# A change to a kernel

A Trainium2 kernel in Tile for eight cores. Each change is traced through the code before it is run; then its result is given, and at the end why.

## The inputs

From the reference program:

~~~python
kernel_name = 'mk_cond_resid_d2_seqx_r4_f5b6bb'
~~~

The reference program's inputs, by name, type and shape, before any split over the cores:

~~~text
x: bfloat16 [16, 256, 256]
cond_1024: bfloat16 [16, 256]
L0_cond_Wx: bfloat16 [256, 1024]
L0_cond_Wh: bfloat16 [256, 1024]
L0_cond_b: bfloat16 [1024]
L1_cond_base_up: bfloat16 [256, 256]
L1_cond_base_down: bfloat16 [256, 256]
L1_cond_ln_gamma: bfloat16 [256]
L1_cond_ln_beta: bfloat16 [256]
L1_cond_W1: bfloat16 [256, 256]
L1_cond_bias1: bfloat16 [256]
L1_cond_W2: bfloat16 [256, 8192]
L1_cond_bias2: bfloat16 [8192]
~~~

## The kernel

This version passes the check below.

~~~python
from concourse import mybir
import concourse.bass as bass
from concourse.masks import make_identity
F = mybir.dt.float32
BF = mybir.dt.bfloat16
AF = mybir.ActivationFunctionType
ALU = mybir.AluOpType
ET = mybir.EngineType
T = 256
RING = 160
CH = 32
L1_CHUNKS = [(0, 128), (128, 64), (192, 32), (224, 16), (240, 16)]
SEND = {"PE": 31, "ACT": 26, "DVE": 28, "POOL": 27}
RECV = {"PE": 29, "ACT": 8, "DVE": 7, "POOL": 35}
INF = 1 << 60
def input_shard_spec():
    m = ("core_a", "core_b", "hbm")
    return {"x": (m, None, None), "cond_1024": (m, None)}
class Op:
    def __init__(self, eng, hold, lat, deps, emit, prio=(0, 0), fill=False, t0=0, opens=None, closes=None, bank=None, window=None, after=()):
        self.eng, self.hold, self.lat = eng, hold, lat
        self.deps = [d for d in deps if d is not None]
        self.after = [d for d in after if d is not None]
        self.emit, self.prio, self.fill = emit, prio, fill
        self.opens, self.closes, self.bank, self.window = opens, closes, bank, window
        self.ready = t0
        self.users = []
        self.start = None
def schedule(ops):
    for n, o in enumerate(ops):
        o.seq, o.ndep = n, len(o.deps) + len(o.after)
        for d in o.deps:
            d.users.append((o, True))
        for d in o.after:
            d.users.append((o, False))
    queue = {e: [] for e in ("PE", "ACT", "DVE", "POOL")}
    free = {e: 0 for e in queue}
    bank_free = {}
    for o in ops:
        if o.ndep == 0:
            queue[o.eng].append(o)
    order, now, left = [], 0, len(ops)
    def bank_ok(o):
        if o.bank is None:
            return True
        b = bank_free.get(o.bank, 0)
        return b <= now and (o.window is None or b == 0 or now <= b + o.window)
    while left:
        progressed = False
        for e, q in queue.items():
            if free[e] > now or not q:
                continue
            best, nxt = None, INF
            for o in q:
                if not o.fill:
                    if o.ready <= now:
                        if best is None or (o.prio, o.seq) < (best.prio, best.seq):
                            best = o
                    else:
                        nxt = min(nxt, o.ready)
            if best is None:
                for o in q:
                    if o.fill and o.ready <= now and now + o.hold <= nxt + 5 and bank_ok(o):
                        if best is None or (o.prio, o.seq) < (best.prio, best.seq):
                            best = o
            if best is None:
                continue
            o = best
            q.remove(o)
            o.start = now
            free[e] = now + o.hold
            order.append(o)
            left -= 1
            progressed = True
            if o.opens is not None:
                bank_free[o.opens] = INF
            if o.closes is not None:
                bank_free[o.closes] = now + o.lat + 60
            for u, data in o.users:
                u.ndep -= 1
                r = now + o.hold if not data or u.eng == e == "PE" else now + o.lat + SEND[e] + RECV[u.eng]
                u.ready = max(u.ready, r)
                if u.ndep == 0:
                    queue[u.eng].append(u)
        if progressed:
            continue
        c = []
        for e, q in queue.items():
            if q and free[e] > now:
                c.append(free[e])
            for o in q:
                if o.ready > now:
                    c.append(o.ready)
        for b in bank_free.values():
            if now < b < INF:
                c.append(b)
        if not c:
            assert any(o.window for q in queue.values() for o in q), "schedule is stuck"
            for q in queue.values():
                for o in q:
                    o.window = None
            continue
        now = min(c)
    return order
def kernel(tc, ins, outs):
    nc = tc.nc
    out = outs[0]
    x, cond = ins["x"], ins["cond_1024"]
    from contextlib import ExitStack
    with ExitStack() as stack:
        sb = stack.enter_context(tc.tile_pool(name="sb", bufs=1))
        ps = stack.enter_context(tc.tile_pool(name="ps", bufs=1, space=bass.MemoryType.PSUM))
        def st(shape, dt, name):
            return sb.tile(shape, dt, name=name)
        xF = st([64, 256], BF, "xF")
        xn = [st([128, 2, 256], BF, f"xn{b}") for b in range(2)]
        wx = st([128, 2, 1024], BF, "wx")
        wh = st([128, 2, 1024], BF, "wh")
        biasm = st([128, 1024], BF, "biasm")
        condn = st([2, 256], BF, "condn")
        gam = st([2, 256], BF, "gam")
        bet = st([2, 256], BF, "bet")
        bd = st([128, 2, 256], BF, "bd")
        bu = st([128, 2, 256], BF, "bu")
        w1 = st([128, 2, 256], BF, "w1")
        b1t = st([128, 2], BF, "b1t")
        w2 = st([128, 2, 8192], BF, "w2")
        b2t = st([128, 4, 2, 8], BF, "b2t")
        ident = st([128, 128], BF, "ident")
        identh = st([128, 128], BF, "identh")
        nc.scalar.preload_act_table_set("sigmoid_and_others")
        xr = x.rearrange("s t d -> t s d")
        nc.sync.dma_start(out=xF[:], in_=x[:, 0:CH, :])
        wxr = ins["L0_cond_Wx"].rearrange("(k p) n -> p k n", p=128)
        whr = ins["L0_cond_Wh"].rearrange("(k p) n -> p k n", p=128)
        nc.scalar.dma_start(out=wx[:, :, 0:512], in_=wxr[:, :, 0:512])
        nc.sync.dma_start(out=wx[:, :, 768:1024], in_=wxr[:, :, 768:1024])
        nc.scalar.dma_start(out=wh[:, :, 0:512], in_=whr[:, :, 0:512])
        nc.sync.dma_start(out=wh[:, :, 768:1024], in_=whr[:, :, 768:1024])
        nc.scalar.dma_start(out=wx[:, :, 512:768], in_=wxr[:, :, 512:768])
        nc.sync.dma_start(out=wh[:, :, 512:768], in_=whr[:, :, 512:768])
        nc.vector.memset(biasm[:].bitcast(F), 0.0)
        nc.gpsimd.dma_start(out=condn[:], in_=cond[:, :])
        make_identity(nc, ident[:])
        nc.gpsimd.dma_start(out=biasm[0:1, :], in_=ins["L0_cond_b"][:].unsqueeze(0))
        for b in range(2):
            nc.sync.dma_start(out=xn[b][:], in_=xr[b * 128:(b + 1) * 128])
        nc.gpsimd.dma_start(out=gam[:], in_=ins["L1_cond_ln_gamma"][:].unsqueeze(0).to_broadcast([2, 256]))
        nc.gpsimd.dma_start(out=bet[:], in_=ins["L1_cond_ln_beta"][:].unsqueeze(0).to_broadcast([2, 256]))
        nc.sync.dma_start(out=w1[:], in_=ins["L1_cond_W1"].rearrange("(k p) n -> p k n", p=128))
        nc.gpsimd.dma_start(out=b1t[:], in_=ins["L1_cond_bias1"].rearrange("(h p) -> p h", p=128))
        nc.sync.dma_start(out=bd[:], in_=ins["L1_cond_base_down"].rearrange("(k p) n -> p k n", p=128))
        nc.sync.dma_start(out=bu[:], in_=ins["L1_cond_base_up"].rearrange("(k p) n -> p k n", p=128))
        w2r = ins["L1_cond_W2"].rearrange("(k p) n -> p k n", p=128)
        for q in range(4):
            nc.sync.dma_start(out=w2[:, :, q * 2048:(q + 1) * 2048], in_=w2r[:, :, q * 2048:(q + 1) * 2048])
        nc.sync.dma_start(out=b2t[:], in_=ins["L1_cond_bias2"].rearrange("(w h p r) -> p w h r", w=4, h=2, p=128))
        mov2 = st([128, CH], BF, "mov2")
        mov4 = st([128, CH], BF, "mov4")
        nc.vector.memset(mov2[:], 2.0)
        nc.vector.memset(mov4[:], 4.0)
        xF2 = st([128, 2, 2 * CH], BF, "xF2")
        xF4 = st([128, 2, 2 * CH], BF, "xF4")
        xT2 = [[st([128, T], BF, f"xT2{s}{k}") for k in range(2)] for s in range(2)]
        xT4 = [[st([128, T], BF, f"xT4{s}{k}") for k in range(2)] for s in range(2)]
        h0g = st([128, 2, 2], BF, "h0g")
        hT = [[st([128, T + 1], BF, f"hT{s}{k}") for k in range(2)] for s in range(2)]
        whg = st([128, 2, 256], BF, "whg")
        GT = [[[st([128, 6], F, f"g{s}{k}{p}") for p in range(2)] for k in range(2)] for s in range(2)]
        TO = [st([128, 2], F, f"to{s}") for s in range(2)]
        JK = [[st([128, 4], F, f"jk{s}{k}") for k in range(2)] for s in range(2)]
        z = [[ps.tile([128, 512], F, name=f"z{s}{k}") for k in range(2)] for s in range(2)]
        zo = ps.tile([128, 512], F, name="zo")
        pL = ps.tile([128, 512], F, name="pL")
        pM, pP = pL[:, 0:256], pL[:, 256:512]
        pT = [ps.tile([128, 512], F, name=f"pT{k}") for k in range(2)]
        yT = [[st([128, T], BF, f"yT{s}{k}") for k in range(2)] for s in range(2)]
        gl = [[st([128, T], BF, f"gl{s}{k}") for k in range(2)] for s in range(2)]
        m1 = [[st([128, 256], BF, f"m1{s}{k}") for k in range(2)] for s in range(2)]
        m2 = [[st([128, 256], BF, f"m2{s}{k}") for k in range(2)] for s in range(2)]
        mine = [st([128, 2, 256], BF, f"mine{c}") for c in range(len(L1_CHUNKS))]
        every = [st([128, 8, 2, 256], BF, f"every{c}") for c in range(len(L1_CHUNKS))]
        for s in range(2):
            for k in range(2):
                for p in range(2):
                    nc.vector.memset(GT[s][k][p][:, 3:5], 1.0)
                nc.vector.memset(GT[s][k][0][:, 5:6], 0.0)
        ops = []
        def add(*a, **k):
            op = Op(*a, **k)
            ops.append(op)
            return op
        def pe(n, deps, emit, **k):
            h = max(27, n / 1.2)
            return add("PE", h, h + 133, deps, emit, **k)
        def act(n, deps, emit, psum=True, **k):
            h = (51 if psum else 93) + n * 0.833
            return add("ACT", h, h + (119 if psum else 109), deps, emit, **k)
        def dve(n, deps, emit, **k):
            h = 66 + n * 1.04
            return add("DVE", h, h + 93, deps, emit, **k)
        started = set()
        def mm(bank, o, lhsT, rhs, start=False):
            if bank is not None:
                start = bank not in started
                started.add(bank)
            nc.tensor.matmul(o, lhsT=lhsT, rhs=rhs, start=start, stop=True, skip_group_check=True)
        def wcol(g, hi):
            return {"i": 0, "f": 256, "o": 512, "g": 768}[g] + hi * 128
        xfirst = []
        for k in range(2):
            def e(k=k):
                nc.tensor.transpose(pT[k][:, 0:32].bitcast(BF), xF[:, k * 128:(k + 1) * 128], ident[0:64, 0:64])
            tr = pe(64, [], e, prio=(-9, 0), t0=2200)
            for dst, f in ((xF2, 2.0), (xF4, 4.0)):
                def e(k=k, dst=dst, f=f):
                    if k == 0:
                        nc.vector.tensor_scalar(dst[:, k, :], pT[k][:, 0:32].bitcast(BF), f, None, op0=ALU.mult)
                    else:
                        nc.scalar.mul(dst[:, k, :], pT[k][:, 0:32].bitcast(BF), f)
                xfirst.append((dve if k == 0 else act)(64, [tr], e, prio=(-9, 0)))
        xf = {(g, k): xfirst[2 * k + (1 if g == "g" else 0)] for g in "ifog" for k in range(2)}
        htr = []
        for k in range(2):
            def e(k=k):
                nc.tensor.transpose(pL[:, k:k + 1].bitcast(BF), condn[:, k * 128:(k + 1) * 128], ident[0:2, 0:2])
            htr.append(pe(2, [], e, prio=(-9, 1), t0=3400))
        h0 = {}
        for k in range(2):
            for s in range(2):
                def e(s=s, k=k):
                    nc.vector.tensor_scalar(hT[s][k][:, 0:1], pL[:, k:k + 1].bitcast(BF)[:, s:s + 1], 2.0, None, op0=ALU.mult)
                h0[(s, k)] = dve(1, htr, e, prio=(-7, s))
        def e():
            nc.vector.tensor_scalar(h0g[:].rearrange("p k s -> p (k s)"), pL[:, 0:2].bitcast(BF), 4.0, None, op0=ALU.mult)
        h0gop = dve(4, htr, e, prio=(-7, 0))
        def e():
            nc.vector.tensor_scalar(whg[:], wh[:, :, 768:1024], 2.0, None, op0=ALU.mult)
        wsc = dve(128, [], e, prio=(-5, 0), t0=4600)
        idh = dve(32, [], lambda: nc.vector.tensor_scalar(identh[:], ident[:], 0.5, None, op0=ALU.mult), prio=(-4, 0), t0=5000)
        xcopy = {}
        xlast = [h0gop] + list(h0.values())
        for b in range(2):
            for s in range(2):
                for k in range(2):
                    def e(b=b, s=s, k=k):
                        nc.tensor.transpose(pL[:, 0:64].bitcast(BF), xn[b][:, s, k * 128:(k + 1) * 128], ident[:])
                    tr = pe(128, xlast, e, prio=(-2, 0), fill=True, t0=9000)
                    def e1(b=b, s=s, k=k):
                        nc.vector.tensor_scalar(xT2[s][k][:, b * 128:(b + 1) * 128], pL[:, 0:64].bitcast(BF), 2.0, None, op0=ALU.mult)
                    xlast = [dve(128, [tr], e1, prio=(-2, 0), fill=True)]
                    for q in range(2):
                        def e2(b=b, s=s, k=k, q=q):
                            nc.scalar.mul(xT4[s][k][:, b * 128 + q * 64:b * 128 + (q + 1) * 64], pL[:, q * 32:(q + 1) * 32].bitcast(BF), 4.0)
                        xlast.append(act(64, [tr], e2, prio=(-2, 0), fill=True))
                    xcopy[(b, s, k)] = xlast
        gate_op = {}
        mul_op = {}
        step_mm = {}
        pre_ops = {}
        opend = [[], []]
        o_op = {}
        def ocols(t, n, s):
            a = (t % 128) * 4
            return zo[:, a:a + 4 * n].rearrange("p (t s m) -> p t s m", s=2, m=2)[:, :, s, :]
        def slot(t):
            return t % RING
        def prefill(c, s):
            t0 = c * CH
            blk = t0 // 128
            first = c == 0
            res = {}
            for bi in (0, 1, 2):
                bank = ("z", s, bi) if bi < 2 else "zo"
                deps0 = [] if first else xcopy[(blk, s, 0)] + xcopy[(blk, s, 1)]
                if bi < 2 and t0 >= RING:
                    def ez(s=s, bi=bi, t0=t0):
                        nc.vector.memset(z[s][bi][:, slot(t0) * 3:(slot(t0) + CH) * 3], 0.0)
                    zz = add("DVE", 7 + 3 * CH * 1.04, 90 + 3 * CH * 1.04, [gate_op[(s, bi, t0 - RING + CH - 1)]], ez, prio=(c, -1), fill=True, bank=bank, window=250)
                    deps0.append(zz)
                if bi == 2 and t0 >= 128:
                    def ez(s=s, t0=t0):
                        nc.vector.memset(ocols(t0, CH, s), 0.0)
                    deps0.append(add("DVE", 7 + 2 * CH * 1.04, 90 + 2 * CH * 1.04, [o_op[(s, t0 - 128 + CH - 1)]], ez, prio=(c, -1), fill=True, bank=bank, window=40))
                todo = [(g, bi) for g in "gif"] if bi < 2 else [("o", 0), ("o", 1)]
                lst = []
                for m, (g, hi) in enumerate(todo):
                    col = wcol(g, hi)
                    for j in range(3):
                        def e(s=s, bi=bi, m=m, g=g, col=col, j=j, t0=t0, bank=bank):
                            if bi < 2:
                                o = z[s][bi][:, slot(t0) * 3:(slot(t0) + CH) * 3].rearrange("p (t m) -> p t m", m=3)[:, :, m]
                            else:
                                o = ocols(t0, CH, s)[:, :, m]
                            if j == 0:
                                mm(bank, o, biasm[:, col:col + 128], (mov4 if g == "g" else mov2)[:])
                            else:
                                if first:
                                    xx = (xF4 if g == "g" else xF2)[:, j - 1, s * CH:(s + 1) * CH]
                                else:
                                    xx = (xT4 if g == "g" else xT2)[s][j - 1][:, t0:t0 + CH]
                                mm(bank, o, wx[:, j - 1, col:col + 128], xx)
                        if bi == 2 and not first:
                            opend[s].append((e, lst, deps0))
                            continue
                        if first:
                            lst.append(pe(CH, [] if j == 0 else [xf[(g, j - 1)]], e, prio=(-6, s), t0=3900 if j == 0 else {"g": 3500, "o": 5000}.get(g, 3100)))
                        else:
                            lst.append(pe(CH, deps0 if j == 0 else lst[-1:], e, prio=(c, 0), fill=True, bank=bank))
                res[bi] = lst
            pre_ops[(c, s)] = res
        hop = {(s, k): h0[(s, k)] for s in range(2) for k in range(2)}
        def step(t, s):
            c = t // CH
            newchunk = t % CH == 0
            grp = {0: [], 1: [], 2: []}
            for k in range(2):
                hd = [hop[(s, k)]]
                if t == 0:
                    hd.append(h0gop)
                    if s == 1:
                        hd.append(gate_op[(0, 1, 0)])
                elif t == 1:
                    hd.append(wsc)
                for hi in range(2):
                    for m, g in enumerate("gif"):
                        def e(k=k, hi=hi, m=m, g=g):
                            col = wcol(g, hi)
                            w, hh = wh[:, k, col:col + 128], hT[s][k][:, t:t + 1]
                            if g == "g":
                                if t == 0:
                                    hh = h0g[:, k, s:s + 1]
                                else:
                                    w = whg[:, k, hi * 128:(hi + 1) * 128]
                            mm(("z", s, hi), z[s][hi][:, slot(t) * 3 + m:slot(t) * 3 + m + 1], w, hh)
                        grp[hi].append(pe(1, hd + (pre_ops[(c, s)][hi] if newchunk else []), e, prio=(t, hi), opens=("z", s, hi), t0=4600 if g == "g" else 4300))
            if opend[s] and t % 2 == 0:
                e, lst, od = opend[s].pop(0)
                lst.append(pe(CH, grp[1][-1:] + lst[-1:] + od, e, prio=(t, 4)))
            for k in range(2):
                for hi in range(2):
                    def e(k=k, hi=hi):
                        col = wcol("o", hi)
                        mm("zo", ocols(t, 1, s)[:, 0, hi:hi + 1], wh[:, k, col:col + 128], hT[s][k][:, t:t + 1])
                    grp[2].append(pe(1, [hop[(s, k)], o_op.get((1 - s, t - 1 + s))] + (pre_ops[(c, s)][2] if newchunk else []), e, prio=(t, 5), opens="zo", t0=5400))
            def eo():
                nc.scalar.activation(TO[s][:], ocols(t, 1, s)[:, 0, :], AF.Tanh, scale=0.25)
            oo = o_op[(s, t)] = act(2, grp[2], eo, prio=(t, 2), closes="zo")
            p = t % 2
            for hi in range(2):
                G, GN = GT[s][hi][p], GT[s][hi][1 - p]
                def eg(hi=hi, G=G):
                    nc.scalar.activation(G[:, 0:3], z[s][hi][:, slot(t) * 3:slot(t) * 3 + 3], AF.Tanh, scale=0.25)
                g = act(3, grp[hi], eg, prio=(t, hi), closes=("z", s, hi))
                gate_op[(s, hi, t)] = g
                def et(hi=hi, G=G, GN=GN):
                    a = G[:]
                    in1 = bass.AP(a.tensor, a.offset, [list(a.ap[0]), [0, 2], [5, 2]])
                    nc.vector.tensor_tensor_reduce(
                        out=JK[s][hi][:].rearrange("p (a b) -> p a b", a=2),
                        in0=G[:, 1:5].rearrange("p (a b) -> p a b", a=2), in1=in1,
                        scale=0.5, scalar=0.0, op0=ALU.mult, op1=ALU.add, accum_out=GN[:, 5:6])
                tt = add("DVE", 81, 170, [g], et, prio=(t, hi))
                th = pT[hi][:, s:s + 1]
                def ec(hi=hi, GN=GN, th=th):
                    nc.scalar.activation(th, GN[:, 5:6], AF.Tanh)
                tcn = add("ACT", 94, 175, [tt, mul_op.get((1 - s, hi, t - 1 + s))], ec, prio=(t, -1))
                def em(hi=hi, th=th):
                    nc.vector.scalar_tensor_tensor(hT[s][hi][:, t + 1:t + 2], TO[s][:, hi:hi + 1], 1.0, th, op0=ALU.add, op1=ALU.mult)
                hop[(s, hi)] = mul_op[(s, hi, t)] = add("DVE", 72, 163, [tcn, oo], em, prio=(t, -1))
        wprio = (1, 0)
        def conditioning():
            f = dict(fill=True, prio=(1.5, 0))
            TB = 30000
            stats = st([2, 6], F, "stats")
            mv = st([2, 2], F, "mv")
            rstd = st([2, 1], F, "rstd")
            mhalf = st([2, 1], F, "mhalf")
            cnf = st([2, 256], F, "cnf")
            cnp = st([128, 256], BF, "cnp")
            cT = st([128, 2, 2], BF, "cT")
            b1f = st([128, 2], F, "b1f")
            u = st([128, 2, 2], F, "u")
            er = st([128, 2, 2], F, "er")
            hid = st([128, 2, 2], BF, "hid")
            AL = [st([128, 4, 32], BF, f"AL{h}") for h in range(2)]
            AR = [st([128, 4, 32], BF, f"AR{h}") for h in range(2)]
            LT = [st([128, 128], BF, f"LT{h}") for h in range(2)]
            RT = [st([128, 256], BF, f"RT{j}") for j in range(4)]
            nc.gpsimd.memset(mhalf[:], -0.5)
            nc.gpsimd.memset(cnp[:], 0.0)
            for h in range(2):
                nc.gpsimd.memset(AL[h][:], 0.0)
                nc.gpsimd.memset(AR[h][:], 0.0)
            for j in range(4):
                nc.gpsimd.memset(RT[j][:], 0.0)
            a = dve(256, [], lambda: nc.vector.bn_stats(out=stats[:], in_=condn[:]), t0=TB, **f)
            a = dve(6, [a], lambda: nc.vector.bn_aggr(out=mv[:], in_=stats[:]), **f)
            a = dve(1, [a], lambda: nc.vector.tensor_scalar(mv[:, 1:2], mv[:, 1:2], 1e-5, None, op0=ALU.add), **f)
            a = add("POOL", 600, 650, [a], lambda: nc.gpsimd.tensor_tensor(rstd[:], mv[:, 1:2], mhalf[:], ALU.pow))
            a = dve(256, [a], lambda: nc.vector.tensor_scalar(cnf[:], condn[:], mv[:, 0:1], rstd[:], op0=ALU.subtract, op1=ALU.mult), **f)
            a = dve(256, [a], lambda: nc.vector.tensor_tensor(cnf[:], cnf[:], gam[:], ALU.mult), **f)
            a = dve(256, [a], lambda: nc.vector.tensor_tensor(cnp[0:2, :], cnf[:], bet[:], ALU.add), **f)
            for h in range(2):
                a = pe(128, [a] + xcopy[(1, 1, 1)], lambda h=h: nc.tensor.transpose(pM[:, 0:64].bitcast(BF), cnp[:, h * 128:(h + 1) * 128], ident[:]), **f)
                a = dve(2, [a], lambda h=h: nc.vector.tensor_copy(cT[:, h, :], pM[:, 0:1].bitcast(BF)), **f)
            for ih in range(2):
                for h in range(2):
                    a = pe(2, [a], lambda ih=ih, h=h: mm(None, pM[:, ih * 2:ih * 2 + 2], w1[:, h, ih * 128:(ih + 1) * 128], cT[:, h, :], start=(h == 0)), **f)
            bb = dve(2, [], lambda: nc.vector.tensor_copy(b1f[:], b1t[:]), t0=TB, **f)
            l = []
            for ih in range(2):
                l.append(dve(2, [a, bb], lambda ih=ih: nc.vector.tensor_scalar(u[:, ih, :], pM[:, ih * 2:ih * 2 + 2], b1f[:, ih:ih + 1], None, op0=ALU.add), **f))
            a = act(4, l, lambda: nc.scalar.activation(er[:], u[:], AF.Erf, scale=0.7071067811865476), psum=False, **f)
            a = dve(4, [a], lambda: nc.vector.scalar_tensor_tensor(hid[:], er[:], 1.0, u[:], op0=ALU.add, op1=ALU.mult), **f)
            pw = pP[:, 0:128].rearrange("p (w h r s) -> p w h r s", w=4, h=2, r=8)
            for w in range(4):
                for h in range(2):
                    for r in range(8):
                        for k in range(2):
                            def e(w=w, h=h, r=r, k=k):
                                c0 = w * 2048 + h * 1024 + r
                                mm(None, pw[:, w, h, r, :], w2[:, k, c0:c0 + 1017:8], hid[:, k, :], start=(k == 0))
                            a = add("PE", 62, 200, [a], e, t0=45000, **f)
            l = []
            for s in range(2):
                for prod, (wl, wr) in enumerate(((2, 3), (1, 0))):
                    j = 2 * s + prod
                    for h in range(2):
                        for dst, w in ((AL, wl), (AR, wr)):
                            def e(dst=dst, w=w, h=h, s=s, j=j):
                                nc.vector.scalar_tensor_tensor(dst[h][:, j, 0:8], pw[:, w, h, :, s], 0.5, b2t[:, w, h, :], op0=ALU.mult, op1=ALU.add)
                            l.append(dve(8, [a], e, **f))
            for h in range(2):
                a = pe(128, l, lambda h=h: nc.tensor.transpose(pM[:, 0:64].bitcast(BF), AL[h][:].rearrange("p a b -> p (a b)"), ident[:]), **f)
                a = dve(128, [a], lambda h=h: nc.vector.tensor_copy(LT[h][:], pM[:, 0:64].bitcast(BF)), **f)
                l.append(a)
                a = pe(128, l, lambda h=h: nc.tensor.transpose(pP[:, 0:64].bitcast(BF), AR[h][:].rearrange("p a b -> p (a b)"), ident[:]), **f)
                for j in range(4):
                    a = dve(128, [a], lambda h=h, j=j: nc.vector.tensor_copy(RT[j][j * 32:j * 32 + 32, h * 128:(h + 1) * 128], pP[j * 32:j * 32 + 32, 0:64].bitcast(BF)), **f)
                l.append(a)
            last = {0: l[-1:]}
            done = {}
            n = 0
            for s in range(2):
                for prod in range(2):
                    j = 2 * s + prod
                    for h in range(2):
                        bank = pL
                        b = 0
                        a = None
                        for q in range(2):
                            cs = slice(q * 128, q * 128 + 128)
                            a = pe(128, l + last[b] + [a], lambda j=j, h=h, cs=cs, q=q: mm(None, bank[:, cs], LT[h][:], RT[j][:, cs], start=q == 0), **f)
                        if prod == 0:
                            for q in range(2):
                                cs = slice(q * 128, q * 128 + 128)
                                a = pe(128, [a], lambda h=h, cs=cs: mm(None, bank[:, cs], ident[:], bd[:, h, cs]), **f)
                        else:
                            for kh in range(2):
                                a = pe(128, [a], lambda h=h, kh=kh, bank=bank: mm(None, bank[:, kh * 128:(kh + 1) * 128], bu[:, kh, h * 128:(h + 1) * 128], ident[:]), **f)
                        dst = (m1 if prod == 0 else m2)[s][h]
                        sc = 0.5
                        src = a
                        a = dve(128, [src], lambda dst=dst, bank=bank, sc=sc: nc.vector.tensor_scalar(dst[:, 0:128], bank[:, 0:128], sc, None, op0=ALU.mult), **f)
                        q2 = [a]
                        for q in range(2, 4):
                            q2.append(act(64, [src], lambda dst=dst, bank=bank, sc=sc, q=q: nc.scalar.mul(dst[:, q * 64:(q + 1) * 64], bank[:, q * 64:(q + 1) * 64], sc), **f))
                        l = q2
                        last[b] = q2
                        done[(prod, s, h)] = q2
                        n += 1
            return done, last
        def send(ci, t0, n, ev):
            def e():
                me, ev_t = mine[ci], every[ci]
                with tc.collective(replica_groups=[list(range(8))], shared_outs=[ev_t[0:n]], sems=1) as cc:
                    (recv,) = cc.sems
                    cc.remote_dma_broadcast_einops(ev_t[0:n].rearrange("p r s k -> p r (s k)"), me[0:n].rearrange("p s k -> p (s k)"), remote_sem=recv, repeat="R p f -> S p R f")
                    cc.wait_inc(recv, 16, acquire=[ev_t[0:n]])
                nc.sync.dma_start(out=out[:, t0:t0 + n, :].rearrange("b t k -> t b k"), in_=ev_t[0:n].rearrange("p r s k -> p (r s) k"))
            add("POOL", 3000, 6000, ev, e)
        def yop(s, k, t0, t1, **f):
            def e():
                nc.vector.tensor_tensor(yT[s][k][:, t0:t1], hT[s][k][:, t0 + 1:t1 + 1], xT2[s][k][:, t0:t1], ALU.add)
            return dve(t1 - t0, [mul_op[(s, k, t1 - 1)]], e, **f)
        def l1_chunk(ci, t0, n, wdone, last):
            f = dict(fill=True, prio=(1000 + ci, 0))
            t1 = t0 + n
            E = st([128, 2, 128], F, f"erf{ci}")
            ev = []
            for s in range(2):
                ys = [yop(s, k, t0, t1, **f) for k in range(2)]
                a = None
                for lh in range(2):
                    for k in range(2):
                        def e(s=s, lh=lh, k=k):
                            mm(None, pM[:, lh * n:(lh + 1) * n], m1[s][k][:, lh * 128:(lh + 1) * 128], yT[s][k][:, t0:t1], start=(k == 0))
                        a = pe(n, [ys[k], a] + last[0] + wdone[(0, s, k)], e, **f)
                gs = []
                for lh in range(2):
                    b = []
                    for q0 in range(0, n, 64):
                        q1 = min(n, q0 + 64)
                        def e(lh=lh, q0=q0, q1=q1):
                            nc.scalar.activation(E[:, lh, q0:q1], pM[:, lh * n + q0:lh * n + q1], AF.Erf, scale=0.7071067811865476)
                        b.append(act(q1 - q0, [a], e, **f))
                    def e2(s=s, lh=lh):
                        nc.vector.scalar_tensor_tensor(gl[s][lh][:, t0:t1], E[:, lh, 0:n], 1.0, pM[:, lh * n:(lh + 1) * n], op0=ALU.add, op1=ALU.mult)
                    gs.append(dve(n, b, e2, **f))
                a = None
                for kh in range(2):
                    for lh in range(2):
                        def e(s=s, kh=kh, lh=lh):
                            mm(None, pP[0:n, kh * 128:(kh + 1) * 128], gl[s][lh][:, t0:t1], m2[s][lh][:, kh * 128:(kh + 1) * 128], start=(lh == 0))
                        a = pe(128, gs + [a] + wdone[(1, s, lh)], e, **f)
                    def e(s=s, kh=kh):
                        mm(None, pP[0:n, kh * 128:(kh + 1) * 128], yT[s][kh][:, t0:t1], identh[:])
                    a = pe(128, [a, idh], e, **f)
                for kh in range(2):
                    def e(s=s, kh=kh):
                        nc.vector.tensor_copy(mine[ci][0:n, s, kh * 128:(kh + 1) * 128], pP[0:n, kh * 128:(kh + 1) * 128])
                    b = dve(128, [a], e, **f)
                    ev.append(b)
                last[0] = [b]
            send(ci, t0, n, ev)
        def l1_tail(ci, t0, n, wdone, last):
            f = dict(prio=(2000, 0))
            t1 = t0 + n
            E = [st([128, 2, n], F, f"erft{s}") for s in range(2)]
            G = [st([128, 2, n], BF, f"glt{s}") for s in range(2)]
            ev = []
            for s in range(2):
                if s == 0:
                    mb, mfree = pL, last[0]
                    ob, ofree = [z[0][0], z[0][1]], [gate_op[(0, 0, T - 1)], gate_op[(0, 1, T - 1)]]
                else:
                    mb, mfree = zo, [o_op[(1, T - 1)]]
                    ob, ofree = [z[1][0], z[1][1]], [gate_op[(1, 0, T - 1)], gate_op[(1, 1, T - 1)]]
                a = []
                for part in range(2):
                    for k in range(2):
                        for lh in range(2):
                            def e(s=s, k=k, lh=lh, part=part, mb=mb):
                                src = hT[s][k][:, t0 + 1:t1 + 1] if part else xT2[s][k][:, t0:t1]
                                mm(None, mb[:, lh * n:(lh + 1) * n], m1[s][k][:, lh * 128:(lh + 1) * 128], src, start=(part == 0 and k == 0 and lh == 0))
                            a = [pe(n, a + (mfree if part == 0 else [mul_op[(s, k, T - 1)]]) + wdone[(0, s, k)], e, **f)]
                ys = [yop(s, k, t0, t1, prio=(2001, 0)) for k in range(2)]
                def e(s=s, mb=mb):
                    nc.scalar.activation(E[s][:].rearrange("p l n -> p (l n)"), mb[:, 0:2 * n], AF.Erf, scale=0.7071067811865476)
                b = act(2 * n, a, e, **f)
                def e(s=s, mb=mb):
                    nc.vector.scalar_tensor_tensor(G[s][:].rearrange("p l n -> p (l n)"), E[s][:].rearrange("p l n -> p (l n)"), 1.0, mb[:, 0:2 * n], op0=ALU.add, op1=ALU.mult)
                g = dve(2 * n, [b], e, **f)
                for kh in range(2):
                    def e(s=s, kh=kh, ob=ob):
                        mm(None, ob[kh][0:n, 0:128], yT[s][kh][:, t0:t1], identh[:], start=True)
                    pe(128, [ys[kh], ofree[kh]], e, prio=(2001, 0))
                for kh in range(2):
                    for lh in range(2):
                        def e(s=s, kh=kh, lh=lh, ob=ob):
                            mm(None, ob[kh][0:n, 0:128], G[s][:, lh, :], m2[s][lh][:, kh * 128:(kh + 1) * 128])
                        a = pe(128, [g] + wdone[(1, s, lh)], e, prio=(2002, 0))
                    def e(s=s, kh=kh, ob=ob):
                        o = mine[ci][0:n, s, kh * 128:(kh + 1) * 128]
                        if kh == 0:
                            nc.vector.tensor_copy(o, ob[kh][0:n, 0:128])
                        else:
                            nc.scalar.copy(o, ob[kh][0:n, 0:128])
                    ev.append((dve if kh == 0 else act)(128, [a], e, prio=(2002, 0)))
            send(ci, t0, n, ev)
        for s in range(2):
            prefill(0, s)
        ndone = {}
        wdone = last = None
        for t in range(T):
            if t % CH == 8 and t // CH + 1 < T // CH:
                for s in range(2):
                    prefill(t // CH + 1, s)
            if t == 12:
                wdone, last = conditioning()
            for s in range(2):
                step(t, s)
            for ci, (t0, n) in enumerate(L1_CHUNKS):
                if t0 + n - 1 == t:
                    (l1_tail if t == T - 1 else l1_chunk)(ci, t0, n, wdone, last)
        order = schedule(ops)
        with tc.manual_schedule(engines={ET.PE, ET.Activation, ET.DVE}):
            for op in order:
                op.emit()
~~~

## The check

Each version is built for the chip and then run in the instruction-level simulator with its race detector on. The run must end, and the outputs must be finite and agree with the reference within bounds. A version can fail by a data race, a semaphore race, a deadlock, NaN or inf, wrong values, a read of memory that it has not written, or a refusal by the build. The simulator fills memory that was never written with NaN and refuses most reads of bytes that still belong to an earlier tile. Tile gives a tile its slot at its first write; tiles of one tag take their slots in the order in which the code first writes them, while other ready work may be reordered; a deadlock over slots is found when the kernel is built. The race detector takes semaphore waits and drains, with what follows from them, as order. Queue order serves between TensorE's matmuls and transposes, except in the row-tile case below; on another engine it does not order a compute instruction's write after an earlier compute instruction's read, whatever the distance. It also counts as data races, when nothing orders them, two engines on one PSUM bank and 32-partition quadrant, reads included; two matmuls from different row tiles of one tiling mode into one bank and quadrant; and two Pool instructions in which different Q7 cores both read or both write the same 16 partitions, the cores being counted from each operand's start partition. A wait on an engine's compute instruction covers its earlier compute instructions. Most reads of SBUF or PSUM bytes last written under another tensor's name are refused, padding included.

## Change 1, to the kernel above

~~~diff
--- before.py
+++ after.py
@@ -130,7 +130,7 @@
         identh = st([128, 128], BF, "identh")
         nc.scalar.preload_act_table_set("sigmoid_and_others")
         xr = x.rearrange("s t d -> t s d")
-        nc.sync.dma_start(out=xF[:], in_=x[:, 0:CH, :])
+        nc.sync.dma_start(out=xF[:].rearrange("(s t) d -> s t d", s=2), in_=x[:, 0:CH, :])
         wxr = ins["L0_cond_Wx"].rearrange("(k p) n -> p k n", p=128)
         whr = ins["L0_cond_Wh"].rearrange("(k p) n -> p k n", p=128)
         nc.scalar.dma_start(out=wx[:, :, 0:512], in_=wxr[:, :, 0:512])
~~~

### Trace

1. The diff has one hunk, one line. The first DMA on the sync queue keeps its source `x[:, 0:CH, :]`. Its destination goes from `xF[:]` to `xF[:].rearrange("(s t) d -> s t d", s=2)`. It touches tile `xF` (pool `sb`, `[64, 256]` BF, own name, `bufs=1`). No PSUM bank, explicit semaphore, tag, tile size or later index changes.

2. Shapes. `CH = 32`, and `xr`, loaded into the `xn` tiles of `[128, 2, 256]`, shows x as (s, t, d) with two sequences. The source is therefore `[2, 32, 256]`, 16384 elements. The old destination was `[64, 256]`, also 16384. The new one is `[2, 32, 256]`, so sizes now agree dimension by dimension, and 2 × 32 = 64 divides correctly. Does the intended row order change? Row p = 32s + t in both versions, so the logical mapping is the same. That question closes on `xF2[:, j - 1, s * CH:(s + 1) * CH]`, which expects sequence s in columns 32s to 32s + 31.

3. The physical pattern. One partition of `xF` holds 256 BF elements, 512 bytes. Counted flat in elements, the old destination is [[256, 64], [1, 256]]: dim 0 steps one partition. The new one is [[8192, 2], [256, 32], [1, 256]]: dim 0 steps 32 partitions, and the second dim steps one whole partition. Is that legal for a DMA on the SBUF side? The Trainium skill, on DMA bandwidth and descriptors, says that an SBUF-side pattern whose non-leading dim steps whole partitions builds and runs but mis-addresses: the partition comes from dim 0 alone, and later steps run inside that partition's row. The exemption is a destination walked through a DGE shape register, and nothing in this line asks for one.

4. The trips by hand under that rule.
   - s = 0, t = 0: partition 0, bytes 0 to 511 of the `xF` row. Correct.
   - s = 0, t = 1: partition 0, bytes 512 to 1023, past the end of `xF`; partition 1 was intended.
   - s = 0, t = 31: partition 0, bytes 15872 to 16383.
   - s = 1, t = 0: partition 32, bytes 0 to 511. Correct.
   - s = 1, t = 31: partition 32, bytes 15872 to 16383.

   Only partitions 0 and 32 of `xF` receive data. Partitions 1 to 31 and 33 to 63 receive none, and 15872 bytes spill beyond the tile in each of the two written partitions.

5. Does another instruction fill the missing partitions? The only other use of the name `xF` is the transpose read; `xF2` and `xF4` are different tiles. No memset covers `xF`, so 62 of its 64 partitions stay unwritten.

6. The first reader is `nc.tensor.transpose(pT[k][:, 0:32].bitcast(BF), xF[:, k * 128:(k + 1) * 128], ident[0:64, 0:64])`, with k = 0 and then k = 1. It takes all 64 partitions, 128 columns each time. For k = 0 that includes partition 1, columns 0 to 127, which nothing wrote. Tile's dependency makes the transpose wait for the DMA, but waiting cannot supply those bytes. This is a read of never-written memory on every schedule. Without a refusal there, NaN would go into `pT[k]`, from which the `xfirst` operations read for `xF2` and `xF4`.

7. The spill also deserves a check. Which tiles lie behind `xF` depends on slot placement, which the printed lines do not fix. The weight tiles `wx` and `wh` are loaded by neighbouring DMAs on the scalar and sync queues, and the skill states that DMAs are not ordered by queue. A collision with those writes, in partitions 0 and 32, is possible as a data race, or as bytes owned under another name. It depends on placement.

8. Could the build refuse first? The same skill page says that only the plain transposed form is rejected by the compiler; this pattern is not transposed. The line has no dtype change that shows, as the old line had the same types on the same queue. A refusal therefore has no supporting line. Flat addressing in the simulator, or a merge of the two dims back into one 64-partition dim, would make the edit harmless; no printed line establishes either.

9. Ranking. Certain under the stated addressing rule is the transpose of `xF` reading partitions 1 to 31 and 33 to 63, never written. The out-of-tile spill comes from the same DMA and falls under the same kind of failure. A race with weight loads is possible but depends on placement. The forecast is a failure by an access outside the tile or a read of unwritten memory, with folding of the pattern as the remaining way to pass.

Verdict before the run: it reads memory that it has not written, or goes out of bounds (chance of passing: 30 in 100).

### Result

The version read memory that it had not written, or went out of bounds.

~~~text
concourse.bass_interp.WorkerFailure: Worker process crashed during simulation: 1 (exit code 1), 2 (exit code 1), 3 (exit code 1), 5 (exit code 1), 6 (exit code 1), 7 (exit code 1), 8 (exit code 1)
Worker 1 raised ValueError: xF_100: access pattern [[8192, 2], [1, 8192]] at element offset 0, with 2-byte elements, spans bytes [0, 16384) of each partition, counted from the tensor's first byte there, but the tensor's bytes there are [0, 512). On trn2 a run past the end does not wrap into the next partition: it lands on whatever is allocated after the tensor in the same one. Keep the access inside the tensor, or allocate one tensor that covers the whole range
(The other workers' errors are in this exception's `raised`, and on stderr.)
~~~

## Trying a fix

Steps 3 and 4 found this fault: the message's pattern [[8192, 2], [1, 8192]] on `xF` is the view of step 3 with its two later dims merged, and the span [0, 16384) against [0, 512) is step 4's spill. A repair must give each sequence its own DMA, with 32 partitions stepped by dim 0.

~~~diff
--- before.py
+++ after.py
@@ -131,5 +131,6 @@
         nc.scalar.preload_act_table_set("sigmoid_and_others")
         xr = x.rearrange("s t d -> t s d")
-        nc.sync.dma_start(out=xF[:].rearrange("(s t) d -> s t d", s=2), in_=x[:, 0:CH, :])
+        for s in range(2):
+            nc.sync.dma_start(out=xF[s * CH:(s + 1) * CH, :], in_=x[s, 0:CH, :])
         wxr = ins["L0_cond_Wx"].rearrange("(k p) n -> p k n", p=128)
         whr = ins["L0_cond_Wh"].rearrange("(k p) n -> p k n", p=128)
~~~

Each DMA now pairs a [32, 256] destination, whose dim 0 steps one partition, with a [32, 256] source, and the two cover partitions 0 to 63 in the order s * 32 + t. The split keeps the explicit match of sequence and step. The new risk is one more DMA on the sync queue; the transpose of `xF` has to wait for both, which Tile's tracking supplies. The name `s` is rebound by later loops before use, so little weighs against a pass. Chance of passing: 94 in 100.

The patched version passed the check.

The run confirms that two DMAs inside `xF` end the refusal and leave every output within bounds; the patched version was not run on a chip. The patch cures the fault and keeps the split by sequence, giving up the single DMA. "A repair must give each sequence its own DMA" is false: plain `xF[:]`, as before the change, loads both sequences in one DMA, though that takes the change back.

## Why change 1 failed

The rule comes from the message and from the Trainium skill's DMA page: an SBUF operand's partition is taken from dim 0 alone, and later steps run inside that partition.

A chip would be harmed (not run): by that page such a DMA builds and runs, putting data in unrelated SBUF bytes. Before the change, plain `xF[:]` kept all 64 partitions in dim 0.

The trace in hindsight. The forecast was right, by the right cause. Steps 3 and 4 decided it and hold: the first applies the dim-0 rule that the message applies, and the second finds the run past the end of the tile.

The run stopped at the DMA's own out-of-tile access, so step 6's unwritten read by the transpose, called certain in step 9, was never reached. Step 9 allowed for either form.

The result settles step 8's doubt: the merge happened inside the partition, not back into a 64-partition dim, and the build did not refuse. Step 7's collision rested on unseen placement and stays unshown; the patched version, writing inside `xF`, does not have it.

To carry over. When a DMA's SBUF-side view splits the partition dimension, write out step and count per dimension: only dim 0 may step partitions, save in a destination walked through a DGE shape register, and the later dims' span, counted from where it starts, must stay inside the tile's bytes in that partition.
